# Two-layer graph kernel: x-transpose PSUM bank, work split for the beta·W2 vector, and per-engine issue order

A Trainium2 kernel in raw Bass, reviewed for correctness before it was run.

## The reference

~~~python
import numpy as np
import jax
import jax.numpy as jnp
def _softmax(x, axis=-1):
    return jax.nn.softmax(x, axis=axis)
def _gelu(x):
    return jax.nn.gelu(x, approximate=True)
def _silu(x):
    return jax.nn.silu(x)
def _sigmoid(x):
    return jax.nn.sigmoid(x)
def _layernorm(x, axis=-1, eps=1e-5):
    m = jnp.mean(x, axis=axis, keepdims=True)
    v = jnp.var(x, axis=axis, keepdims=True)
    return (x - m) / jnp.sqrt(v + eps)
def _scatter_add(tgt, idx, src, axis=0):
    return tgt.at[idx].add(src)
def _segment_sum(src, seg, n):
    return jax.ops.segment_sum(src, seg, n)
kernel_name = 'mk_adj_resnorm_d2_adj_512_f27567'
def setup_inputs(seed: int = 0):
    np.random.seed(seed)
    _w = jnp.asarray
    def _rec_inputs():
        import jax
        import jax.numpy as jnp
        _gk = jax.random.key(seed)
        x = -0.0003929 + 0.9999 * jax.random.normal(jax.random.fold_in(_gk, 1), (128, 128, 512), jnp.float32)
        _w = (1.0 + jnp.arange(128, dtype=jnp.float32)) ** -0.5
        _w = _w / _w.mean()
        _pij = jnp.clip(0.0625 * _w[:, None] * _w[None, :], 0.0, 1.0)
        _a = jax.random.uniform(jax.random.fold_in(_gk, 2), (128, 128, 128)) < _pij
        _a = jnp.logical_or(_a, jnp.eye(128, dtype=bool))
        _af = _a.astype(jnp.float32)
        _af = _af * jax.random.uniform(jax.random.fold_in(_gk, 3), (128, 128, 128), jnp.float32, 0.05, 1)
        adj = _af
        return x, adj
    x, adj = _rec_inputs()
    def _L0_gnn_setup():
        import jax, jax.numpy as jnp
        import numpy as np
        EPS = 1e-06
        key = jax.random.key(seed)
        k1, k2, k3 = jax.random.split(key, 3)
        B, N, F, O = (8, 4096, 512, 512)
        x = jax.random.normal(k1, (B, N, F), dtype=jnp.float32)
        adj = jax.random.uniform(k2, (B, N, N), dtype=jnp.float32)
        W = jax.random.normal(k3, (O, 2 * F), dtype=jnp.float32) * (1.0 / np.sqrt(2 * F))
        return {'x': x, 'adj': adj, 'W': W}
    _L0_gnn_all = _L0_gnn_setup()
    _L0_gnn_in = {k: v for k, v in _L0_gnn_all.items() if k in ('W', )}
    del _L0_gnn_all
    def _L1_gnn_setup():
        import jax, jax.numpy as jnp
        import numpy as np
        EPS_LN = 1e-05
        def hypergraph_conv(x, adj, W, b):
            N, C, _ = adj.shape
            H = (adj != 0).astype(x.dtype)
            w = adj.reshape(N, -1)[:, :C]
            xw = jnp.einsum('ncd,hd->nch', x, W)
            Dn = jnp.einsum('nce,ne->nc', H, w)
            Dn = jnp.where(Dn > 0, 1.0 / Dn, 0.0)
            Be = H.sum(axis=1)
            Be = jnp.where(Be > 0, 1.0 / Be, 0.0)
            m = Be[:, :, None] * jnp.einsum('nce,nch->neh', H, xw)
            out = Dn[:, :, None] * jnp.einsum('nce,neh->nch', H, m)
            return out + b
        def layer_norm(x, g, b):
            mu = jnp.mean(x, axis=-1, keepdims=True)
            var = jnp.var(x, axis=-1, keepdims=True)
            return (x - mu) * jax.lax.rsqrt(var + EPS_LN) * g + b
        key = jax.random.key(seed)
        ks = jax.random.split(key, 4)
        N, C, Din, Dh, Dout = (16, 1024, 512, 1024, 512)
        x = jax.random.normal(ks[0], (N, C, Din), dtype=jnp.float32)
        adj = jax.random.uniform(ks[1], (N, C, C), dtype=jnp.float32, minval=0.1, maxval=1.0)
        W1 = jax.random.normal(ks[2], (Dh, Din), dtype=jnp.float32) * (1.0 / np.sqrt(Din))
        b1 = jnp.zeros((Dh,), dtype=jnp.float32)
        gamma = jnp.ones((Dh,), dtype=jnp.float32)
        beta = jnp.zeros((Dh,), dtype=jnp.float32)
        W2 = jax.random.normal(ks[3], (Dout, Dh), dtype=jnp.float32) * (1.0 / np.sqrt(Dh))
        b2 = jnp.zeros((Dout,), dtype=jnp.float32)
        return {'x': x, 'adj': adj, 'W1': W1, 'b1': b1, 'gamma': gamma, 'beta': beta, 'W2': W2, 'b2': b2}
    _L1_gnn_all = _L1_gnn_setup()
    _L1_gnn_in = {k: v for k, v in _L1_gnn_all.items() if k in ('W1', 'b1', 'gamma', 'beta', 'W2', 'b2', )}
    del _L1_gnn_all
    return {
        "x": x,
        "adj": adj,
        "L0_gnn_W": _L0_gnn_in["W"],
        "L1_gnn_W1": _L1_gnn_in["W1"],
        "L1_gnn_b1": _L1_gnn_in["b1"],
        "L1_gnn_gamma": _L1_gnn_in["gamma"],
        "L1_gnn_beta": _L1_gnn_in["beta"],
        "L1_gnn_W2": _L1_gnn_in["W2"],
        "L1_gnn_b2": _L1_gnn_in["b2"],
    }
def reference(x, adj, L0_gnn_W, L1_gnn_W1, L1_gnn_b1, L1_gnn_gamma, L1_gnn_beta, L1_gnn_W2, L1_gnn_b2):
    import jax
    import jax.numpy as jnp
    def _L0_gnn_ref(x, adj, W):
        import jax, jax.numpy as jnp
        import numpy as np
        EPS = 1e-06
        deg = jnp.sum(adj, axis=-1, keepdims=True)
        agg = jnp.einsum('bij,bjf->bif', adj, x) / jnp.maximum(deg, EPS)
        cat = jnp.concatenate([x, agg], axis=2)
        out = jnp.einsum('bnf,of->bno', cat, W)
        return jax.nn.relu(out)
    def _L1_gnn_ref(x, adj, W1, b1, gamma, beta, W2, b2):
        import jax, jax.numpy as jnp
        import numpy as np
        EPS_LN = 1e-05
        def hypergraph_conv(x, adj, W, b):
            N, C, _ = adj.shape
            H = (adj != 0).astype(x.dtype)
            w = adj.reshape(N, -1)[:, :C]
            xw = jnp.einsum('ncd,hd->nch', x, W)
            Dn = jnp.einsum('nce,ne->nc', H, w)
            Dn = jnp.where(Dn > 0, 1.0 / Dn, 0.0)
            Be = H.sum(axis=1)
            Be = jnp.where(Be > 0, 1.0 / Be, 0.0)
            m = Be[:, :, None] * jnp.einsum('nce,nch->neh', H, xw)
            out = Dn[:, :, None] * jnp.einsum('nce,neh->nch', H, m)
            return out + b
        def layer_norm(x, g, b):
            mu = jnp.mean(x, axis=-1, keepdims=True)
            var = jnp.var(x, axis=-1, keepdims=True)
            return (x - mu) * jax.lax.rsqrt(var + EPS_LN) * g + b
        h = jax.nn.relu(hypergraph_conv(x, adj, W1, b1))
        h = layer_norm(h, gamma, beta)
        y = hypergraph_conv(h, adj, W2, b2)
        return y + x
    x = _layernorm(x + _L0_gnn_ref(x, adj, L0_gnn_W), axis=-1)
    x = _layernorm(x + _L1_gnn_ref(x, adj, L1_gnn_W1, L1_gnn_b1, L1_gnn_gamma, L1_gnn_beta, L1_gnn_W2, L1_gnn_b2), axis=-1)
    return x
_drawn_inputs = setup_inputs
def setup_inputs(seed=0):
    import zlib
    import numpy as np
    out = dict(_drawn_inputs(seed))
    spreads = {'L1_gnn_b1': (0.0, 0.1),
     'L1_gnn_gamma': (1.0, 0.2),
     'L1_gnn_beta': (0.0, 0.1),
     'L1_gnn_b2': (0.0, 0.1)}
    factors = {}
    for name, (base, spread) in spreads.items():
        noise = np.random.default_rng([zlib.crc32(name.encode()), seed]).standard_normal(out[name].shape)
        drawn = base * np.exp(spread * noise) if base else spread * noise
        out[name] = jnp.asarray(drawn.astype(out[name].dtype))
    for name, factor in factors.items():
        out[name] = (out[name] * factor).astype(out[name].dtype)
    return out
~~~

## The kernel before

This version passed the check below.

Parts that the change does not touch are left out, as marked.

~~~python
from contextlib import ExitStack
import concourse.bass as bass
from concourse import mybir
P = 128
BANK = 512
ALU = mybir.AluOpType
ACT = mybir.ActivationFunctionType
F32 = mybir.dt.float32
F32R = mybir.dt.float32r
F16 = mybir.dt.float16
AX_X = mybir.AxisListType.X
DEG_EPS = 1e-6
LN_EPS = 1e-5
PART_SCALE = 256.0
TINY = 1.1754944e-38
def later(g, n):
    return not isinstance(g, int) or g >= n
def within(g, graphs):
    return not isinstance(g, int) or g < graphs
def loads(g, p):
    return (g - p) * 8 + 16
def two_layer_graph_kernel(nc, x, adj, W0, W1, b1, gamma, beta, W2, b2, out):
    GRAPHS, NODES, D = x.shape
    DH = W1.shape[0]
    KD = D // P
    KH = DH // P
    K0 = 2 * KD
    HALVES = DH // BANK
    ADJ_AHEAD, X_AHEAD = 4, 3
    assert NODES == P and D == BANK and DH == 2 * BANK and GRAPHS % 2 == 0 and GRAPHS >= 8
    with ExitStack() as ctx:
        def sb(name, shape, dt=F32):
            return ctx.enter_context(nc.sbuf_tensor(name, shape, dt))
        def sem(name):
            return ctx.enter_context(nc.semaphore(name))
# ... lines 36 to 99 left out
        def bank(name):
            return ctx.enter_context(nc.psum_tensor(name, [P, BANK], F32))
        l0_ps = bank("l0_ps")
        h_ps = [bank("h_ps0"), bank("h_ps1")]
        y_ps = bank("y_ps")
        adj_ps = bank("adj_ps")
        gx_ps = bank("gx_ps")
        gz_ps = [bank("gz_ps0"), bank("gz_ps1")]
        agg_ps, xt_ps = h_ps[0], gz_ps[1]
        w0_loaded = [sem("w0_loaded0"), sem("w0_loaded1")]
        w1_loaded = [sem("w1_loaded0"), sem("w1_loaded1")]
        w2_loaded = [sem("w2_loaded0"), sem("w2_loaded1")]
        gamma_loaded, beta_loaded, bias_loaded = sem("gamma_loaded"), sem("beta_loaded"), sem("bias_loaded")
        consts, ident_made = sem("consts"), sem("ident_made")
        gamma_transposed, gamma_copied = sem("gamma_transposed"), sem("gamma_copied")
        wT_ready, w_hi_done, w_lo_done = sem("wT_ready"), sem("w_hi_done"), sem("w_lo_done")
        v_summed, v_spread, v_ready, v_copied = sem("v_summed"), sem("v_spread"), sem("v_ready"), sem("v_copied")
        x_loaded = [sem("x_loaded0"), sem("x_loaded1")]
        adj_loaded = [sem("adj_loaded0"), sem("adj_loaded1")]
        stored = [sem("stored0"), sem("stored1")]
        deg_summed, deg_guarded, deg_inverted = sem("deg_summed"), sem("deg_guarded"), sem("deg_inverted")
        adj_normed = sem("adj_normed")
        adj_transposed, x_transposed = sem("adj_transposed"), sem("x_transposed")
# ... lines 123 to 157 left out
        TURNS = len(group_ps)
# ... lines 159 to 162 left out
        def _(sp):
            def load_adj(g, p):
                if later(g, 2):
                    sp.wait_ge(adj_transposed, g - 1)
                    sp.wait_ge(adj_normed, g - 1)
                sp.dma_start(adj_in[:, p, :], adj[g]).then_inc(adj_loaded[p], 16)
            def load_x(g, p):
                if later(g, 2):
# ... lines 171 to 196 left out
            for n in range(2):
                sp.wait_ge(wT_ready, (n + 1) * K0 // 2)
                c = slice(n * BANK, (n + 1) * BANK)
                sp.dma_start(w2_rows[:, :, c], w2_dram[:, :, c]).then_inc(w2_loaded[n], 16)
            load_adj(2, 0)
            load_adj(3, 1)
# ... lines 203 to 205 left out
            with sp.Fori(2, GRAPHS - ADJ_AHEAD - 2, 2) as i:
                for e in range(2):
                    iteration(i + e if e else i, e)
            for i in range(GRAPHS - ADJ_AHEAD - 2, GRAPHS):
                iteration(i, i % 2)
            sp.wait_ge(stored[0], 8 * GRAPHS)
            sp.wait_ge(stored[1], 8 * GRAPHS)
        @block.gpsimd
        def _(pool):
            pool.dma_start(gamma_rows[:, :], gamma.rearrange("(k p) -> k p", p=P)).then_inc(gamma_loaded, 16)
            pool.dma_start(beta_all[:, :], beta.rearrange("(a n) -> a n", a=1).to_broadcast([P, DH])).then_inc(
                beta_loaded, 16)
            pool.dma_start(b1_all[:, :], b1.rearrange("(a n) -> a n", a=1).to_broadcast([P, DH])).then_inc(
                bias_loaded, 16)
            pool.dma_start(b2_all[:, :], b2.rearrange("(a n) -> a n", a=1).to_broadcast([P, D])).then_inc(
                bias_loaded, 16)
            nc.gpsimd.memset(ident[:, :], 0.0).then_inc(consts, 1)
            nc.gpsimd.memset(ones[:, :], 1.0).then_inc(consts, 1)
            nc.gpsimd.memset(eps_col[:, :], LN_EPS).then_inc(consts, 1)
            nc.gpsimd.memset(eps_scaled[:, :], LN_EPS / PART_SCALE ** 2).then_inc(consts, 1)
            nc.gpsimd.memset(incT_be[:, P + 1:P + 2], 1.0).then_inc(consts, 1)
            pool.wait_ge(consts, 5)
            nc.gpsimd.affine_select(out=ident[:, :], in_=ident[:, :], compare_op=ALU.not_equal, fill=1.0,
                                    base=0, pattern=[[-1, P]], channel_multiplier=1).then_inc(ident_made, 1)
        @block.tensor
        def _(pe):
            def hi_passes(ps, hi, w_hi, w_lo, first):
                for k in range(len(w_hi)):
                    nc.tensor.matmul(ps[:, :], hi[:, k * P:(k + 1) * P], w_hi[k], start=(first and k == 0), stop=False)
                    nc.tensor.matmul(ps[:, :], hi[:, k * P:(k + 1) * P], w_lo[k], start=False, stop=False)
            def lo_passes(ps, lo, w_hi, last):
                for k in range(len(w_hi)):
                    done = nc.tensor.matmul(ps[:, :], lo[:, k * P:(k + 1) * P], w_hi[k], start=False,
                                            stop=(last and k == len(w_hi) - 1))
# ... lines 240 to 247 left out
            def transpose_adj(g, p):
# ... lines 249 to 252 left out
                pe.wait_ge(adj_normed, g + 1)
                nc.tensor.transpose(adj_ps[:, 0:P], adj_in[:, p, :], ident[:, :])
                nc.tensor.transpose(adj_ps[:, P:2 * P], adj_norm[:, :], ident[:, :]).then_inc(adj_transposed, 1)
            def transpose_x(g, p):
                pe.wait_ge(x_loaded[p], loads(g, p))
                if later(g, 1):
                    pe.wait_ge(xT_lo_done, g)
                if later(g, 2):
                    pe.wait_ge(gzT_lo_done[1], g - 1)
                for k in range(KD):
                    last = nc.tensor.transpose(xt_ps[:, k * P:(k + 1) * P], x_in[:, p, k * P:(k + 1) * P], ident[:, :])
                last.then_inc(x_transposed, 1)
            def aggregate_x(g, p):
                pe.wait_ge(x_loaded[p], loads(g, p))
                if later(g, 1):
# ... lines 268 to 276 left out
                pe.wait_ge(inc_be_done, g + 1)
                nc.tensor.matmul(adj_ps[:, 0:P + 2], incT[:, :], incT_be[:, :], start=True, stop=True).then_inc(
                    G_ready, 1)
            def layer0(g):
                if later(g, 1):
                    pe.wait_ge(r0_done, g)
                pe.wait_ge(xT_hi_done, g + 1)
                hi_passes(l0_ps, xT_hi, [w0_hi[:, k, :] for k in range(KD)], [w0_lo[:, k, :] for k in range(KD)], True)
                pe.wait_ge(xT_lo_done, g + 1)
                lo_passes(l0_ps, xT_lo, [w0_hi[:, k, :] for k in range(KD)], False)
                pe.wait_ge(aggT_hi_done, g + 1)
                hi_passes(l0_ps, aggT_hi, [w0_hi[:, k, :] for k in range(KD, K0)],
                          [w0_lo[:, k, :] for k in range(KD, K0)], False)
                pe.wait_ge(aggT_lo_done, g + 1)
                lo_passes(l0_ps, aggT_lo, [w0_hi[:, k, :] for k in range(KD, K0)], True).then_inc(l0_ready, 1)
            def aggregate_x1(g, p):
                if later(g, 1):
                    pe.wait_ge(gxT_lo_done, g)
                pe.wait_ge(G_lo_done, g + 1)
                pe.wait_ge(x1_lo_done, g + 1)
                by_G(gx_ps, x1_hi, x1_lo, p).then_inc(gx_ready, 1)
            def layer1_w1(g):
                if within(g + 1, GRAPHS):
                    pe.wait_ge(aggT_lo_done, g + 2)
                for n in range(HALVES):
# ... lines 302 to 305 left out
                    cols = slice(n * BANK, (n + 1) * BANK)
                    hi_passes(h_ps[n], gxT_hi, [w1_hi[:, k, cols] for k in range(KD)],
                              [w1_lo[:, k, cols] for k in range(KD)], True)
                    if n == 0:
                        pe.wait_ge(gxT_lo_done, g + 1)
                    lo_passes(h_ps[n], gxT_lo, [w1_hi[:, k, cols] for k in range(KD)], True).then_inc(h_ready[n], 1)
            def aggregate_z(g, p):
                for n in range(2):
                    if n == 1 and within(g + 1, GRAPHS):
                        pe.wait_ge(xT_lo_done, g + 2)
                    if later(g, 1):
                        pe.wait_ge(gzT_lo_done[n], g)
                    pe.wait_ge(z_hi_done, g * 2 + (n + 1))
                    pe.wait_ge(z_lo_done, g * 2 + (n + 1))
                    cols = slice(n * BANK, (n + 1) * BANK)
                    by_G(gz_ps[n], z_hi[:, cols], z_lo[:, cols], p).then_inc(gz_ready[n], 1)
            def layer1_w2(g):
                if later(g, 1):
                    pe.wait_ge(r1_done, g)
                for n in range(2):
                    ks = range(n * KH // 2, (n + 1) * KH // 2)
                    cols = slice(n * BANK, (n + 1) * BANK)
                    pe.wait_ge(gzT_hi_done[n], g + 1)
                    hi_passes(y_ps, gzT_hi[:, cols], [w2_hi[:, k, :] for k in ks], [w2_lo[:, k, :] for k in ks], n == 0)
                    pe.wait_ge(gzT_lo_done[n], g + 1)
                    done = lo_passes(y_ps, gzT_lo[:, cols], [w2_hi[:, k, :] for k in ks], n == 1)
                done.then_inc(y_ready, 1)
            def transpose_weights(first, end):
                for n in range(first, end):
                    rows, o0, k, _, _ = groups[n]
                    if n in group_loaded:
                        pe.wait_ge(group_loaded[n], 16)
                    if n >= TURNS:
                        pe.wait_ge(w_lo_done, n - TURNS + 1)
                    for o in range(4):
                        last = nc.tensor.transpose(group_ps[n % TURNS][:, o * P:(o + 1) * P],
                                                   rows[:, o0 + o, k * P:(k + 1) * P], ident[:, :])
                    last.then_inc(wT_ready, 1)
            pe.wait_ge(ident_made, 1)
            pe.wait_ge(gamma_loaded, 16)
            nc.tensor.transpose(l0_ps[:, 0:KH], gamma_rows[:, :], ident[0:KH, 0:KH]).then_inc(gamma_transposed, 1)
            transpose_adj(0, 0)
            transpose_x(0, 0)
            transpose_weights(0, W1_AT)
            aggregate_x(0, 0)
            transpose_adj(1, 1)
            transpose_weights(W1_AT, W2_AT)
            pe.wait_ge(gamma_copied, 1)
            pe.wait_ge(w_lo_done, W1_AT)
            layer0(0)
            aggregate_x(1, 1)
            transpose_weights(W2_AT, len(groups))
            pe.wait_ge(v_spread, KD)
            pe.wait_ge(w_lo_done, len(groups))
            for k in range(KD):
                last = nc.tensor.matmul(y_ps[:, k * P:(k + 1) * P], ones[:, :], v_diag[:, k, :], start=True, stop=True)
            last.then_inc(v_ready, 1)
            aggregate_x1(0, 0)
            transpose_x(1, 1)
            transpose_adj(2, 0)
            layer1_w1(0)
            pe.wait_ge(v_copied, 1)
            def iteration(i, e):
                if within(i + 1, GRAPHS):
                    layer0(i + 1)
                if within(i + 2, GRAPHS):
                    aggregate_x(i + 2, e)
                aggregate_z(i, e)
                layer1_w2(i)
                if within(i + 1, GRAPHS):
                    aggregate_x1(i + 1, 1 - e)
                if within(i + 2, GRAPHS):
                    transpose_x(i + 2, e)
                if within(i + 3, GRAPHS):
                    transpose_adj(i + 3, 1 - e)
                if within(i + 1, GRAPHS):
                    layer1_w1(i + 1)
            iteration(0, 0)
            iteration(1, 1)
# ... lines 385 to 390 left out
        def _(act):
            def relu(g, n):
                act.wait_ge(h_biased[n], g + 1)
                c = slice(n * BANK, (n + 1) * BANK)
                nc.scalar.activation(h[:, c], h[:, c], ACT.Relu).then_inc(h_relued[n], 1)
            def root_h(g):
                act.wait_ge(mvh_done, g + 1)
                if later(g, 1):
                    act.wait_ge(nbh_done, g)
                    act.wait_ge(z_done, g * 2)
                nc.scalar.activation(sdh[:, 0:1], mvh[:, 1:2], ACT.Sqrt, bias=eps_scaled[:, :],
                                     scale=PART_SCALE ** -2).then_inc(sdh_done, 1)
            def z_high(g):
                act.wait_ge(nbh_done, g + 1)
                for n in range(2):
                    if later(g, 1):
                        act.wait_ge(gz_ready[n], g)
                    c = slice(n * BANK, (n + 1) * BANK)
                    nc.scalar.activation(z_hi[:, c], h[:, c], ACT.Identity, bias=nbh[:, :], scale=sdh[:, 1:2]).then_inc(
                        z_hi_done, 1)
            def gzT_high(g):
                for n in range(2):
                    act.wait_ge(gz_ready[n], g + 1)
                    if later(g, 1):
                        act.wait_ge(y_ready, g)
                    c = slice(n * BANK, (n + 1) * BANK)
                    nc.scalar.activation(gzT_hi[:, c], gz_ps[n][:, :], ACT.Identity).then_inc(gzT_hi_done[n], 1)
            def root0(g):
                act.wait_ge(mv0_done, g + 1)
                nc.scalar.activation(sd0[:, 0:1], mv0[:, 1:2], ACT.Sqrt, bias=eps_col[:, :]).then_inc(sd0_done, 1)
            def x1_high(g, p):
                act.wait_ge(x1_done, g + 1)
                if later(g, 1):
                    act.wait_ge(gx_ready, g)
                nc.scalar.activation(x1_hi[:, :], x1[:, p, :], ACT.Identity, scale=PART_SCALE).then_inc(x1_hi_done, 1)
            def G_high(g, p):
                act.wait_ge(G_ready, g + 1)
                if later(g, 2):
                    act.wait_ge(gz_ready[1], g - 1)
                nc.scalar.activation(G_hi[:, p, :], adj_ps[:, 0:P], ACT.Identity, scale=PART_SCALE).then_inc(
                    G_hi_done, 1)
            def xT_high(g):
                act.wait_ge(x_transposed, g + 1)
                if later(g, 1):
                    act.wait_ge(l0_ready, g)
                nc.scalar.activation(xT_hi[:, :], xt_ps[:, :], ACT.Identity).then_inc(xT_hi_done, 1)
            def gxT_high(g):
                act.wait_ge(gx_ready, g + 1)
                if later(g, 1):
                    act.wait_ge(h_ready[1], g)
                nc.scalar.activation(gxT_hi[:, :], gx_ps[:, :], ACT.Identity).then_inc(gxT_hi_done, 1)
            def aggT_high(g):
                act.wait_ge(agg_ready, g + 1)
                if later(g, 1):
                    act.wait_ge(l0_ready, g)
                nc.scalar.activation(aggT_hi[:, :], agg_ps[:, :], ACT.Identity).then_inc(aggT_hi_done, 1)
            def root1(g):
                act.wait_ge(mv1_done, g + 1)
                nc.scalar.activation(sd1[:, 0:1], mv1[:, 1:2], ACT.Sqrt, bias=eps_col[:, :]).then_inc(sd1_done, 1)
            def normalise_out(g, p):
                act.wait_ge(nb1_done, g + 1)
                if later(g, 2):
                    act.wait_ge(stored[p], loads(g, p) - 16)
                nc.scalar.activation(y_out[:, p, :], r1[:, :], ACT.Identity, bias=nb1[:, :], scale=sd1[:, 1:2]).then_inc(
                    y_done, 1)
            def weights_high(first, end):
                for n in range(first, end):
                    _, _, k, hi, _ = groups[n]
                    act.wait_ge(wT_ready, n + 1)
                    if n >= W2_AT:
                        nc.scalar.activation(hi, group_ps[n % TURNS][:, :], ACT.Identity,
                                             scale=gamma_cols[:, k:k + 1]).then_inc(w_hi_done, 1)
                    else:
                        nc.scalar.activation(hi, group_ps[n % TURNS][:, :], ACT.Identity).then_inc(w_hi_done, 1)
            act.wait_ge(consts, 5)
            xT_high(0)
            weights_high(0, W1_AT)
            aggT_high(0)
            G_high(0, 0)
            weights_high(W1_AT, W2_AT)
            aggT_high(1)
            root0(0)
            act.wait_ge(gamma_copied, 1)
            weights_high(W2_AT, len(groups))
            x1_high(0, 0)
            G_high(1, 1)
            gxT_high(0)
            xT_high(1)
            relu(0, 0)
            def iteration(i, e):
                relu(i, 1)
                root_h(i)
                z_high(i)
                if within(i + 2, GRAPHS):
                    aggT_high(i + 2)
                gzT_high(i)
                if within(i + 1, GRAPHS):
                    root0(i + 1)
                if within(i + 2, GRAPHS):
                    G_high(i + 2, e)
                if within(i + 1, GRAPHS):
                    x1_high(i + 1, 1 - e)
                    gxT_high(i + 1)
                if within(i + 2, GRAPHS):
                    xT_high(i + 2)
                root1(i)
                normalise_out(i, e)
                if within(i + 1, GRAPHS):
                    relu(i + 1, 0)
            iteration(0, 0)
            iteration(1, 1)
            with act.Fori(2, GRAPHS - 4, 2) as i:
                for e in range(2):
                    iteration(i + e if e else i, e)
            for i in range(GRAPHS - 4, GRAPHS):
                iteration(i, i % 2)
        @block.vector
        def _(dve):
            def normalise_adj(g, p, h_stats=None):
                dve.wait_ge(adj_loaded[p], loads(g, p))
                if h_stats is not None:
                    dve.wait_ge(sth_done, h_stats * 2 + 2)
                nc.vector.reduce_sum(deg[:, 0:1], adj_in[:, p, :], axis=AX_X).then_inc(deg_summed, 1)
                if h_stats is not None:
                    aggregate_h()
                dve.wait_ge(deg_summed, g + 1)
                nc.vector.tensor_scalar_max(deg[:, 1:2], deg[:, 0:1], DEG_EPS).then_inc(deg_guarded, 1)
                dve.wait_ge(deg_guarded, g + 1)
                nc.vector.reciprocal(deg[:, 2:3], deg[:, 1:2]).then_inc(deg_inverted, 1)
            def scale_adj(g, p):
                if later(g, 1):
                    dve.wait_ge(adj_transposed, g)
                dve.wait_ge(deg_inverted, g + 1)
                nc.vector.tensor_scalar_mul(adj_norm[:, :], adj_in[:, p, :], deg[:, 2:3]).then_inc(adj_normed, 1)
            def incidence(g):
                dve.wait_ge(adj_transposed, g + 1)
                if later(g, 1):
                    dve.wait_ge(agg_ready, g)
                    dve.wait_ge(G_ready, g)
                nc.vector.tensor_scalar(incT[:, :], adj_ps[:, 0:P], 0.0, 0.0, ALU.not_equal, ALU.add,
                                        accum_out=count[:, 0:1]).then_inc(inc_made, 1)
                nc.vector.tensor_copy(adjT_norm[:, :], adj_ps[:, P:2 * P]).then_inc(adjT_done, 1)
                nc.vector.tensor_copy(incT_be[:, P:P + 1], adj_ps[:, 0:1]).then_inc(w_col_done, 1)
# ... lines 534 to 538 left out
                nc.vector.tensor_scalar_mul(incT_be[:, 0:P], incT[:, :], count[:, 2:3]).then_inc(inc_be_done, 1)
            def copy_G(g, p):
                dve.wait_ge(G_hi_done, g + 1)
                if later(g, 2):
                    dve.wait_ge(gz_ready[1], g - 1)
                nc.vector.scalar_tensor_tensor(out=G_lo[:, p, :], in0=adj_ps[:, 0:P], scalar=PART_SCALE,
                                               in1=G_hi[:, p, :], op0=ALU.mult, op1=ALU.subtract).then_inc(
                    G_lo_done, 1)
                if later(g, 1):
                    dve.wait_ge(dq_done, g)
                nc.vector.tensor_copy(dsum[:, :], adj_ps[:, P:P + 2]).then_inc(dsum_done, 1)
            def degrees(g, p):
                dve.wait_ge(dsum_done, g + 1)
                nc.vector.tensor_scalar_max(dcol[:, 0:1], dsum[:, 0:1], TINY).then_inc(d_guarded, 1)
                nc.vector.tensor_scalar(dcol[:, 1:2], dsum[:, 0:1], 0.0, PART_SCALE ** -2, ALU.is_gt,
                                        ALU.mult).then_inc(d_positive, 1)
                dve.wait_ge(d_guarded, g + 1)
                nc.vector.reciprocal(dcol[:, 2:3], dcol[:, 0:1]).then_inc(d_inverted, 1)
                dve.wait_ge(d_positive, g + 1)
                dve.wait_ge(d_inverted, g + 1)
                nc.vector.tensor_tensor(dn[:, p, 0:1], dcol[:, 1:2], dcol[:, 2:3], ALU.mult).then_inc(dn_done, 1)
                dve.wait_ge(dn_done, g + 1)
                nc.vector.scalar_tensor_tensor(out=dn[:, p, 1:2], in0=dn[:, p, 0:1], scalar=PART_SCALE ** 2,
                                               in1=dsum[:, 1:2], op0=ALU.mult, op1=ALU.mult).then_inc(dq_done, 1)
            def xT_low(g):
                dve.wait_ge(xT_hi_done, g + 1)
                nc.vector.tensor_tensor(xT_lo[:, :], xt_ps[:, :], xT_hi[:, :].bitcast(F32), ALU.subtract).then_inc(
                    xT_lo_done, 1)
            def aggT_low(g, stats0=None):
                dve.wait_ge(aggT_hi_done, g + 1)
                if stats0 is not None:
# ... lines 570 to 572 left out
                if stats0 is not None:
                    aggregate0()
            def gxT_low(g, stats1=None):
                dve.wait_ge(gxT_hi_done, g + 1)
                if stats1 is not None:
                    dve.wait_ge(st1_done, stats1 + 1)
                nc.vector.tensor_tensor(gxT_lo[:, :], gx_ps[:, :], gxT_hi[:, :].bitcast(F32),
                                        ALU.subtract).then_inc(gxT_lo_done, 1)
                if stats1 is not None:
                    aggregate1()
            def gzT_low(g):
                for n in range(2):
                    dve.wait_ge(gzT_hi_done[n], g + 1)
                    c = slice(n * BANK, (n + 1) * BANK)
                    nc.vector.tensor_tensor(gzT_lo[:, c], gz_ps[n][:, :], gzT_hi[:, c].bitcast(F32),
                                            ALU.subtract).then_inc(gzT_lo_done[n], 1)
            def residual0(g, p):
                dve.wait_ge(l0_ready, g + 1)
                if later(g, 1):
                    dve.wait_ge(x1_done, g)
                nc.vector.scalar_tensor_tensor(out=r0[:, :], in0=l0_ps[:, :], scalar=0.0, in1=x_in[:, p, :],
                                               op0=ALU.max, op1=ALU.add).then_inc(r0_done, 1)
                dve.wait_ge(r0_done, g + 1)
                nc.vector.bn_stats(st0[:, :], r0[:, :]).then_inc(st0_done, 1)
            def aggregate0():
                nc.vector.bn_aggr(mv0[:, :], st0[:, :]).then_inc(mv0_done, 1)
            def normalise_x1(g, p):
                dve.wait_ge(sd0_done, g + 1)
                nc.vector.reciprocal(sd0[:, 1:2], sd0[:, 0:1]).then_inc(rs0_done, 1)
# ... lines 602 to 604 left out
                nc.vector.tensor_scalar(x1[:, p, :], r0[:, :], mv0[:, 0:1], sd0[:, 1:2], ALU.subtract,
                                        ALU.mult).then_inc(x1_done, 1)
            def x1_low(g, p):
                dve.wait_ge(x1_hi_done, g + 1)
                nc.vector.scalar_tensor_tensor(out=x1_lo[:, :], in0=x1[:, p, :], scalar=PART_SCALE, in1=x1_hi[:, :],
                                               op0=ALU.mult, op1=ALU.subtract).then_inc(x1_lo_done, 1)
            def z_low(g):
                for n in range(2):
# ... lines 613 to 616 left out
                    nc.vector.tensor_scalar(z[:, c], h[:, c], mvh[:, 0:1], sdh[:, 1:2], ALU.subtract,
                                            ALU.mult).then_inc(z_done, 1)
                for n in range(2):
                    c = slice(n * BANK, (n + 1) * BANK)
                    dve.wait_ge(z_done, g * 2 + 2)
                    dve.wait_ge(z_hi_done, g * 2 + (n + 1))
                    nc.vector.tensor_tensor(z_lo[:, c], z[:, c], z_hi[:, c], ALU.subtract).then_inc(z_lo_done, 1)
            def bias_h(g, p, n):
                dve.wait_ge(h_ready[n], g + 1)
                dve.wait_ge(dn_done, g + 1)
# ... lines 627 to 630 left out
                nc.vector.scalar_tensor_tensor(out=h[:, c], in0=h_ps[n][:, :], scalar=dn[:, p, 0:1], in1=b1_all[:, c],
                                               op0=ALU.mult, op1=ALU.add).then_inc(h_biased[n], 1)
            def stats_h(g, n):
                dve.wait_ge(h_relued[n], g + 1)
                nc.vector.bn_stats(sth[:, n, :], h[:, n * BANK:(n + 1) * BANK]).then_inc(sth_done, 1)
            def aggregate_h():
                nc.vector.bn_aggr(mvh[:, :], sth[:, :, :].rearrange("p a b -> p (a b)")).then_inc(mvh_done, 1)
            def scales_h(g):
# ... lines 639 to 641 left out
                nc.vector.scalar_tensor_tensor(out=nbh[:, :], in0=mvh[:, 0:1], scalar=-1.0, in1=sdh[:, 1:2],
                                               op0=ALU.mult, op1=ALU.mult).then_inc(nbh_done, 1)
            def base(g, p):
                dve.wait_ge(dq_done, g + 1)
                if later(g, 1):
                    dve.wait_ge(base_done, g)
                nc.vector.scalar_tensor_tensor(out=bias_y[:, :], in0=v_all[:, :], scalar=dn[:, p, 1:2], in1=b2_all[:, :],
                                               op0=ALU.mult, op1=ALU.add).then_inc(bias_done, 1)
                dve.wait_ge(bias_done, g + 1)
                dve.wait_ge(x1_done, g + 1)
                if later(g, 1):
                    dve.wait_ge(r1_done, g)
                nc.vector.scalar_tensor_tensor(out=base_y[:, :], in0=x1[:, p, :], scalar=2.0, in1=bias_y[:, :],
                                               op0=ALU.mult, op1=ALU.add).then_inc(base_done, 1)
            def residual1(g, p):
                dve.wait_ge(y_ready, g + 1)
                dve.wait_ge(base_done, g + 1)
                if later(g, 1):
                    dve.wait_ge(y_done, g)
                nc.vector.scalar_tensor_tensor(out=r1[:, :], in0=y_ps[:, :], scalar=dn[:, p, 0:1], in1=base_y[:, :],
                                               op0=ALU.mult, op1=ALU.add).then_inc(r1_done, 1)
                dve.wait_ge(r1_done, g + 1)
                nc.vector.bn_stats(st1[:, :], r1[:, :]).then_inc(st1_done, 1)
            def aggregate1():
                nc.vector.bn_aggr(mv1[:, :], st1[:, :]).then_inc(mv1_done, 1)
            def scales1(g):
# ... lines 668 to 670 left out
                nc.vector.scalar_tensor_tensor(out=nb1[:, :], in0=mv1[:, 0:1], scalar=-1.0, in1=sd1[:, 1:2],
                                               op0=ALU.mult, op1=ALU.mult).then_inc(nb1_done, 1)
            def weights_low(first, end):
                for n in range(first, end):
                    _, _, k, hi, lo = groups[n]
                    dve.wait_ge(w_hi_done, n + 1)
                    if n >= W2_AT:
                        nc.vector.scalar_tensor_tensor(out=lo, in0=group_ps[n % TURNS][:, :],
                                                       scalar=gamma_cols[:, k:k + 1], in1=hi.bitcast(F32),
                                                       op0=ALU.mult, op1=ALU.subtract).then_inc(w_lo_done, 1)
                    else:
                        nc.vector.tensor_tensor(lo, group_ps[n % TURNS][:, :], hi.bitcast(F32),
                                                ALU.subtract).then_inc(w_lo_done, 1)
            normalise_adj(0, 0)
            scale_adj(0, 0)
            dve.wait_ge(gamma_transposed, 1)
            nc.vector.tensor_copy(gamma_cols[:, :], l0_ps[:, 0:KH]).then_inc(gamma_copied, 1)
            dve.wait_ge(consts, 5)
            incidence(0)
            xT_low(0)
            weights_low(0, W1_AT)
            normalise_adj(1, 1)
            scale_adj(1, 1)
            aggT_low(0)
            copy_G(0, 0)
            degrees(0, 0)
            incidence(1)
            weights_low(W1_AT, W2_AT)
            normalise_adj(2, 0)
            scale_adj(2, 0)
            residual0(0, 0)
            aggT_low(1, stats0=0)
            dve.wait_ge(beta_loaded, 16)
            dve.wait_ge(w2_loaded[0], 16)
            dve.wait_ge(w2_loaded[1], 16)
            dve.wait_ge(wT_ready, W2_AT)
            for k in range(KD):
                nc.vector.tensor_tensor_reduce(out=stage_b[:, k * DH:(k + 1) * DH], in0=w2_rows[:, k, :],
                                               in1=beta_all[:, :], scale=1.0, scalar=0.0, op0=ALU.mult, op1=ALU.add,
                                               accum_out=v_cols[:, k:k + 1]).then_inc(v_summed, 1)
            weights_low(W2_AT, len(groups))
            dve.wait_ge(v_summed, KD)
            dve.wait_ge(ident_made, 1)
            for k in range(KD):
                nc.vector.tensor_scalar_mul(v_diag[:, k, :], ident[:, :], v_cols[:, k:k + 1]).then_inc(v_spread, 1)
            normalise_x1(0, 0)
            x1_low(0, 0)
            copy_G(1, 1)
            dve.wait_ge(v_ready, 1)
            nc.vector.tensor_copy(v_all[:, :], y_ps[:, :]).then_inc(v_copied, 1)
            gxT_low(0)
            xT_low(1)
            incidence(2)
            degrees(1, 1)
            dve.wait_ge(v_copied, 1)
            dve.wait_ge(bias_loaded, 32)
            bias_h(0, 0, 0)
            stats_h(0, 0)
            def iteration(i, e):
                bias_h(i, e, 1)
                stats_h(i, 1)
                if within(i + 3, GRAPHS):
                    normalise_adj(i + 3, 1 - e, h_stats=i)
                else:
                    dve.wait_ge(sth_done, i * 2 + 2)
                    aggregate_h()
                scales_h(i)
                z_low(i)
                if within(i + 3, GRAPHS):
                    scale_adj(i + 3, 1 - e)
                if within(i + 1, GRAPHS):
                    residual0(i + 1, 1 - e)
                if within(i + 2, GRAPHS):
                    aggT_low(i + 2, stats0=i + 1)
                elif within(i + 1, GRAPHS):
                    dve.wait_ge(st0_done, i + 2)
                    aggregate0()
                gzT_low(i)
                if within(i + 1, GRAPHS):
                    normalise_x1(i + 1, 1 - e)
                if within(i + 2, GRAPHS):
                    copy_G(i + 2, e)
                if within(i + 1, GRAPHS):
                    x1_low(i + 1, 1 - e)
                base(i, e)
                residual1(i, e)
                if within(i + 1, GRAPHS):
                    gxT_low(i + 1, stats1=i)
                else:
                    dve.wait_ge(st1_done, i + 1)
                    aggregate1()
                if within(i + 2, GRAPHS):
                    xT_low(i + 2)
                if within(i + 3, GRAPHS):
                    incidence(i + 3)
                scales1(i)
                if within(i + 2, GRAPHS):
                    degrees(i + 2, e)
                if within(i + 1, GRAPHS):
                    bias_h(i + 1, 1 - e, 0)
                    stats_h(i + 1, 0)
# ... lines 772 to 778 left out
_INS = ["x", "adj", "L0_gnn_W", "L1_gnn_W1", "L1_gnn_b1", "L1_gnn_gamma", "L1_gnn_beta", "L1_gnn_W2", "L1_gnn_b2"]
def kernel(**inputs):
# ... lines 781 to 785 left out
    for name in _INS:
        a = np.ascontiguousarray(inputs[name])
        arrays[f"in_{name}"] = a
        args.append(nc.dram_tensor(f"in_{name}", a.shape, mybir.dt.from_np(a.dtype), kind="ExternalInput").ap())
    out = nc.dram_tensor("out_0", inputs["x"].shape, F32, kind="ExternalOutput").ap()
# ... lines 791 to 794 left out
~~~

## The change

The change shortens stalls between engines. The x transposes move into the `gx_ps` bank, so they can be issued before the second-layer matmul instead of waiting on `gz_ps[1]`. The one-off beta·W2 vector leaves VectorE: GpSimd forms the products and ScalarE sums them through its accumulator. The last low-part passes of layer 1's second matmul become `layer1_w2_rest`, and degree sums, adjacency scaling and x splits are reordered so that each engine finds ready work.

~~~diff
--- before.py
+++ after.py
@@ -104,16 +104,17 @@
         y_ps = bank("y_ps")
         adj_ps = bank("adj_ps")
         gx_ps = bank("gx_ps")
         gz_ps = [bank("gz_ps0"), bank("gz_ps1")]
-        agg_ps, xt_ps = h_ps[0], gz_ps[1]
+        agg_ps, xt_ps = h_ps[0], gx_ps
         w0_loaded = [sem("w0_loaded0"), sem("w0_loaded1")]
         w1_loaded = [sem("w1_loaded0"), sem("w1_loaded1")]
         w2_loaded = [sem("w2_loaded0"), sem("w2_loaded1")]
         gamma_loaded, beta_loaded, bias_loaded = sem("gamma_loaded"), sem("beta_loaded"), sem("bias_loaded")
         consts, ident_made = sem("consts"), sem("ident_made")
         gamma_transposed, gamma_copied = sem("gamma_transposed"), sem("gamma_copied")
         wT_ready, w_hi_done, w_lo_done = sem("wT_ready"), sem("w_hi_done"), sem("w_lo_done")
+        v_product_done = sem("v_product_done")
         v_summed, v_spread, v_ready, v_copied = sem("v_summed"), sem("v_spread"), sem("v_ready"), sem("v_copied")
         x_loaded = [sem("x_loaded0"), sem("x_loaded1")]
         adj_loaded = [sem("adj_loaded0"), sem("adj_loaded1")]
         stored = [sem("stored0"), sem("stored1")]
@@ -211,23 +212,30 @@
             sp.wait_ge(stored[0], 8 * GRAPHS)
             sp.wait_ge(stored[1], 8 * GRAPHS)
         @block.gpsimd
         def _(pool):
-            pool.dma_start(gamma_rows[:, :], gamma.rearrange("(k p) -> k p", p=P)).then_inc(gamma_loaded, 16)
-            pool.dma_start(beta_all[:, :], beta.rearrange("(a n) -> a n", a=1).to_broadcast([P, DH])).then_inc(
-                beta_loaded, 16)
-            pool.dma_start(b1_all[:, :], b1.rearrange("(a n) -> a n", a=1).to_broadcast([P, DH])).then_inc(
-                bias_loaded, 16)
-            pool.dma_start(b2_all[:, :], b2.rearrange("(a n) -> a n", a=1).to_broadcast([P, D])).then_inc(
-                bias_loaded, 16)
             nc.gpsimd.memset(ident[:, :], 0.0).then_inc(consts, 1)
             nc.gpsimd.memset(ones[:, :], 1.0).then_inc(consts, 1)
             nc.gpsimd.memset(eps_col[:, :], LN_EPS).then_inc(consts, 1)
             nc.gpsimd.memset(eps_scaled[:, :], LN_EPS / PART_SCALE ** 2).then_inc(consts, 1)
             nc.gpsimd.memset(incT_be[:, P + 1:P + 2], 1.0).then_inc(consts, 1)
             pool.wait_ge(consts, 5)
             nc.gpsimd.affine_select(out=ident[:, :], in_=ident[:, :], compare_op=ALU.not_equal, fill=1.0,
                                     base=0, pattern=[[-1, P]], channel_multiplier=1).then_inc(ident_made, 1)
+            pool.dma_start(gamma_rows[:, :], gamma.rearrange("(k p) -> k p", p=P)).then_inc(gamma_loaded, 16)
+            pool.dma_start(beta_all[:, :], beta.rearrange("(a n) -> a n", a=1).to_broadcast([P, DH])).then_inc(
+                beta_loaded, 16)
+            pool.dma_start(b1_all[:, :], b1.rearrange("(a n) -> a n", a=1).to_broadcast([P, DH])).then_inc(
+                bias_loaded, 16)
+            pool.dma_start(b2_all[:, :], b2.rearrange("(a n) -> a n", a=1).to_broadcast([P, D])).then_inc(
+                bias_loaded, 16)
+            pool.wait_ge(beta_loaded, 16)
+            pool.wait_ge(w2_loaded[0], 16)
+            pool.wait_ge(w2_loaded[1], 16)
+            pool.wait_ge(wT_ready, W2_AT)
+            for k in range(KD):
+                nc.gpsimd.tensor_tensor(stage_b[:, k * DH:(k + 1) * DH], w2_rows[:, k, :], beta_all[:, :],
+                                        ALU.mult).then_inc(v_product_done, 1)
         @block.tensor
         def _(pe):
             def hi_passes(ps, hi, w_hi, w_lo, first):
                 for k in range(len(w_hi)):
@@ -257,9 +265,9 @@
                 pe.wait_ge(x_loaded[p], loads(g, p))
                 if later(g, 1):
                     pe.wait_ge(xT_lo_done, g)
                 if later(g, 2):
-                    pe.wait_ge(gzT_lo_done[1], g - 1)
+                    pe.wait_ge(gxT_lo_done, g - 1)
                 for k in range(KD):
                     last = nc.tensor.transpose(xt_ps[:, k * P:(k + 1) * P], x_in[:, p, k * P:(k + 1) * P], ident[:, :])
                 last.then_inc(x_transposed, 1)
             def aggregate_x(g, p):
@@ -281,18 +289,20 @@
                 if later(g, 1):
                     pe.wait_ge(r0_done, g)
                 pe.wait_ge(xT_hi_done, g + 1)
                 hi_passes(l0_ps, xT_hi, [w0_hi[:, k, :] for k in range(KD)], [w0_lo[:, k, :] for k in range(KD)], True)
-                pe.wait_ge(xT_lo_done, g + 1)
-                lo_passes(l0_ps, xT_lo, [w0_hi[:, k, :] for k in range(KD)], False)
                 pe.wait_ge(aggT_hi_done, g + 1)
                 hi_passes(l0_ps, aggT_hi, [w0_hi[:, k, :] for k in range(KD, K0)],
                           [w0_lo[:, k, :] for k in range(KD, K0)], False)
+                pe.wait_ge(xT_lo_done, g + 1)
+                lo_passes(l0_ps, xT_lo, [w0_hi[:, k, :] for k in range(KD)], False)
                 pe.wait_ge(aggT_lo_done, g + 1)
                 lo_passes(l0_ps, aggT_lo, [w0_hi[:, k, :] for k in range(KD, K0)], True).then_inc(l0_ready, 1)
             def aggregate_x1(g, p):
                 if later(g, 1):
                     pe.wait_ge(gxT_lo_done, g)
+                if within(g + 1, GRAPHS):
+                    pe.wait_ge(xT_lo_done, g + 2)
                 pe.wait_ge(G_lo_done, g + 1)
                 pe.wait_ge(x1_lo_done, g + 1)
                 by_G(gx_ps, x1_hi, x1_lo, p).then_inc(gx_ready, 1)
             def layer1_w1(g):
@@ -310,10 +320,8 @@
                         pe.wait_ge(gxT_lo_done, g + 1)
                     lo_passes(h_ps[n], gxT_lo, [w1_hi[:, k, cols] for k in range(KD)], True).then_inc(h_ready[n], 1)
             def aggregate_z(g, p):
                 for n in range(2):
-                    if n == 1 and within(g + 1, GRAPHS):
-                        pe.wait_ge(xT_lo_done, g + 2)
                     if later(g, 1):
                         pe.wait_ge(gzT_lo_done[n], g)
                     pe.wait_ge(z_hi_done, g * 2 + (n + 1))
                     pe.wait_ge(z_lo_done, g * 2 + (n + 1))
@@ -321,16 +329,21 @@
                     by_G(gz_ps[n], z_hi[:, cols], z_lo[:, cols], p).then_inc(gz_ready[n], 1)
             def layer1_w2(g):
                 if later(g, 1):
                     pe.wait_ge(r1_done, g)
+                else:
+                    pe.wait_ge(v_copied, 1)
                 for n in range(2):
                     ks = range(n * KH // 2, (n + 1) * KH // 2)
-                    cols = slice(n * BANK, (n + 1) * BANK)
                     pe.wait_ge(gzT_hi_done[n], g + 1)
-                    hi_passes(y_ps, gzT_hi[:, cols], [w2_hi[:, k, :] for k in ks], [w2_lo[:, k, :] for k in ks], n == 0)
-                    pe.wait_ge(gzT_lo_done[n], g + 1)
-                    done = lo_passes(y_ps, gzT_lo[:, cols], [w2_hi[:, k, :] for k in ks], n == 1)
-                done.then_inc(y_ready, 1)
+                    hi_passes(y_ps, gzT_hi[:, n * BANK:(n + 1) * BANK], [w2_hi[:, k, :] for k in ks],
+                              [w2_lo[:, k, :] for k in ks], n == 0)
+                pe.wait_ge(gzT_lo_done[0], g + 1)
+                lo_passes(y_ps, gzT_lo[:, 0:BANK], [w2_hi[:, k, :] for k in range(KH // 2)], False)
+            def layer1_w2_rest(g):
+                pe.wait_ge(gzT_lo_done[1], g + 1)
+                lo_passes(y_ps, gzT_lo[:, BANK:DH], [w2_hi[:, k, :] for k in range(KH // 2, KH)], True).then_inc(
+                    y_ready, 1)
             def transpose_weights(first, end):
                 for n in range(first, end):
                     rows, o0, k, _, _ = groups[n]
                     if n in group_loaded:
@@ -341,42 +354,42 @@
                         last = nc.tensor.transpose(group_ps[n % TURNS][:, o * P:(o + 1) * P],
                                                    rows[:, o0 + o, k * P:(k + 1) * P], ident[:, :])
                     last.then_inc(wT_ready, 1)
             pe.wait_ge(ident_made, 1)
-            pe.wait_ge(gamma_loaded, 16)
-            nc.tensor.transpose(l0_ps[:, 0:KH], gamma_rows[:, :], ident[0:KH, 0:KH]).then_inc(gamma_transposed, 1)
             transpose_adj(0, 0)
             transpose_x(0, 0)
             transpose_weights(0, W1_AT)
+            pe.wait_ge(gamma_loaded, 16)
+            nc.tensor.transpose(l0_ps[:, 0:KH], gamma_rows[:, :], ident[0:KH, 0:KH]).then_inc(gamma_transposed, 1)
             aggregate_x(0, 0)
             transpose_adj(1, 1)
             transpose_weights(W1_AT, W2_AT)
             pe.wait_ge(gamma_copied, 1)
             pe.wait_ge(w_lo_done, W1_AT)
             layer0(0)
             aggregate_x(1, 1)
             transpose_weights(W2_AT, len(groups))
+            transpose_x(1, 1)
+            aggregate_x1(0, 0)
+            transpose_adj(2, 0)
+            pe.wait_ge(w_lo_done, len(groups))
+            layer1_w1(0)
             pe.wait_ge(v_spread, KD)
-            pe.wait_ge(w_lo_done, len(groups))
             for k in range(KD):
                 last = nc.tensor.matmul(y_ps[:, k * P:(k + 1) * P], ones[:, :], v_diag[:, k, :], start=True, stop=True)
             last.then_inc(v_ready, 1)
-            aggregate_x1(0, 0)
-            transpose_x(1, 1)
-            transpose_adj(2, 0)
-            layer1_w1(0)
-            pe.wait_ge(v_copied, 1)
             def iteration(i, e):
                 if within(i + 1, GRAPHS):
                     layer0(i + 1)
                 if within(i + 2, GRAPHS):
                     aggregate_x(i + 2, e)
                 aggregate_z(i, e)
-                layer1_w2(i)
-                if within(i + 1, GRAPHS):
-                    aggregate_x1(i + 1, 1 - e)
                 if within(i + 2, GRAPHS):
                     transpose_x(i + 2, e)
+                layer1_w2(i)
+                if within(i + 1, GRAPHS):
+                    aggregate_x1(i + 1, 1 - e)
+                layer1_w2_rest(i)
                 if within(i + 3, GRAPHS):
                     transpose_adj(i + 3, 1 - e)
                 if within(i + 1, GRAPHS):
                     layer1_w1(i + 1)
@@ -473,27 +486,31 @@
             act.wait_ge(gamma_copied, 1)
             weights_high(W2_AT, len(groups))
             x1_high(0, 0)
             G_high(1, 1)
+            xT_high(1)
             gxT_high(0)
-            xT_high(1)
             relu(0, 0)
+            for k in range(KD):
+                act.wait_ge(v_product_done, k + 1)
+                nc.scalar.activation(stage_b[:, k * DH:(k + 1) * DH], stage_b[:, k * DH:(k + 1) * DH], ACT.Identity,
+                                     accum_out=v_cols[:, k:k + 1]).then_inc(v_summed, 1)
             def iteration(i, e):
                 relu(i, 1)
                 root_h(i)
                 z_high(i)
                 if within(i + 2, GRAPHS):
                     aggT_high(i + 2)
                 gzT_high(i)
+                if within(i + 2, GRAPHS):
+                    xT_high(i + 2)
                 if within(i + 1, GRAPHS):
                     root0(i + 1)
                 if within(i + 2, GRAPHS):
                     G_high(i + 2, e)
                 if within(i + 1, GRAPHS):
                     x1_high(i + 1, 1 - e)
                     gxT_high(i + 1)
-                if within(i + 2, GRAPHS):
-                    xT_high(i + 2)
                 root1(i)
                 normalise_out(i, e)
                 if within(i + 1, GRAPHS):
                     relu(i + 1, 0)
@@ -505,17 +522,18 @@
             for i in range(GRAPHS - 4, GRAPHS):
                 iteration(i, i % 2)
         @block.vector
         def _(dve):
-            def normalise_adj(g, p, h_stats=None):
+            def sum_adj(g, p):
                 dve.wait_ge(adj_loaded[p], loads(g, p))
+                nc.vector.reduce_sum(deg[:, 0:1], adj_in[:, p, :], axis=AX_X).then_inc(deg_summed, 1)
+            def invert_deg(g, h_stats=None):
+                dve.wait_ge(deg_summed, g + 1)
                 if h_stats is not None:
                     dve.wait_ge(sth_done, h_stats * 2 + 2)
-                nc.vector.reduce_sum(deg[:, 0:1], adj_in[:, p, :], axis=AX_X).then_inc(deg_summed, 1)
+                nc.vector.tensor_scalar_max(deg[:, 1:2], deg[:, 0:1], DEG_EPS).then_inc(deg_guarded, 1)
                 if h_stats is not None:
                     aggregate_h()
-                dve.wait_ge(deg_summed, g + 1)
-                nc.vector.tensor_scalar_max(deg[:, 1:2], deg[:, 0:1], DEG_EPS).then_inc(deg_guarded, 1)
                 dve.wait_ge(deg_guarded, g + 1)
                 nc.vector.reciprocal(deg[:, 2:3], deg[:, 1:2]).then_inc(deg_inverted, 1)
             def scale_adj(g, p):
                 if later(g, 1):
@@ -680,65 +698,59 @@
                                                        op0=ALU.mult, op1=ALU.subtract).then_inc(w_lo_done, 1)
                     else:
                         nc.vector.tensor_tensor(lo, group_ps[n % TURNS][:, :], hi.bitcast(F32),
                                                 ALU.subtract).then_inc(w_lo_done, 1)
-            normalise_adj(0, 0)
+            sum_adj(0, 0)
+            invert_deg(0)
             scale_adj(0, 0)
-            dve.wait_ge(gamma_transposed, 1)
-            nc.vector.tensor_copy(gamma_cols[:, :], l0_ps[:, 0:KH]).then_inc(gamma_copied, 1)
             dve.wait_ge(consts, 5)
             incidence(0)
             xT_low(0)
             weights_low(0, W1_AT)
-            normalise_adj(1, 1)
+            sum_adj(1, 1)
+            invert_deg(1)
             scale_adj(1, 1)
             aggT_low(0)
             copy_G(0, 0)
+            dve.wait_ge(gamma_transposed, 1)
+            nc.vector.tensor_copy(gamma_cols[:, :], l0_ps[:, 0:KH]).then_inc(gamma_copied, 1)
             degrees(0, 0)
             incidence(1)
             weights_low(W1_AT, W2_AT)
-            normalise_adj(2, 0)
+            sum_adj(2, 0)
+            invert_deg(2)
             scale_adj(2, 0)
             residual0(0, 0)
             aggT_low(1, stats0=0)
-            dve.wait_ge(beta_loaded, 16)
-            dve.wait_ge(w2_loaded[0], 16)
-            dve.wait_ge(w2_loaded[1], 16)
-            dve.wait_ge(wT_ready, W2_AT)
-            for k in range(KD):
-                nc.vector.tensor_tensor_reduce(out=stage_b[:, k * DH:(k + 1) * DH], in0=w2_rows[:, k, :],
-                                               in1=beta_all[:, :], scale=1.0, scalar=0.0, op0=ALU.mult, op1=ALU.add,
-                                               accum_out=v_cols[:, k:k + 1]).then_inc(v_summed, 1)
             weights_low(W2_AT, len(groups))
+            normalise_x1(0, 0)
+            x1_low(0, 0)
+            copy_G(1, 1)
+            xT_low(1)
+            gxT_low(0)
+            incidence(2)
+            degrees(1, 1)
+            dve.wait_ge(bias_loaded, 32)
+            bias_h(0, 0, 0)
+            stats_h(0, 0)
             dve.wait_ge(v_summed, KD)
             dve.wait_ge(ident_made, 1)
             for k in range(KD):
                 nc.vector.tensor_scalar_mul(v_diag[:, k, :], ident[:, :], v_cols[:, k:k + 1]).then_inc(v_spread, 1)
-            normalise_x1(0, 0)
-            x1_low(0, 0)
-            copy_G(1, 1)
             dve.wait_ge(v_ready, 1)
             nc.vector.tensor_copy(v_all[:, :], y_ps[:, :]).then_inc(v_copied, 1)
-            gxT_low(0)
-            xT_low(1)
-            incidence(2)
-            degrees(1, 1)
-            dve.wait_ge(v_copied, 1)
-            dve.wait_ge(bias_loaded, 32)
-            bias_h(0, 0, 0)
-            stats_h(0, 0)
             def iteration(i, e):
                 bias_h(i, e, 1)
+                if within(i + 3, GRAPHS):
+                    sum_adj(i + 3, 1 - e)
                 stats_h(i, 1)
                 if within(i + 3, GRAPHS):
-                    normalise_adj(i + 3, 1 - e, h_stats=i)
+                    invert_deg(i + 3, h_stats=i)
                 else:
                     dve.wait_ge(sth_done, i * 2 + 2)
                     aggregate_h()
                 scales_h(i)
                 z_low(i)
-                if within(i + 3, GRAPHS):
-                    scale_adj(i + 3, 1 - e)
                 if within(i + 1, GRAPHS):
                     residual0(i + 1, 1 - e)
                 if within(i + 2, GRAPHS):
                     aggT_low(i + 2, stats0=i + 1)
@@ -748,20 +760,21 @@
                 gzT_low(i)
                 if within(i + 1, GRAPHS):
                     normalise_x1(i + 1, 1 - e)
                 if within(i + 2, GRAPHS):
+                    xT_low(i + 2)
                     copy_G(i + 2, e)
                 if within(i + 1, GRAPHS):
                     x1_low(i + 1, 1 - e)
                 base(i, e)
+                if within(i + 3, GRAPHS):
+                    scale_adj(i + 3, 1 - e)
                 residual1(i, e)
                 if within(i + 1, GRAPHS):
                     gxT_low(i + 1, stats1=i)
                 else:
                     dve.wait_ge(st1_done, i + 1)
                     aggregate1()
-                if within(i + 2, GRAPHS):
-                    xT_low(i + 2)
                 if within(i + 3, GRAPHS):
                     incidence(i + 3)
                 scales1(i)
                 if within(i + 2, GRAPHS):
~~~

## The check

The check is the build for the chip, then a run in the instruction-level simulator with its race detector on. The run must end, and the outputs must be finite and agree with the reference within bounds. The ways it can end:

A. it passes
B. a data race: two accesses to the same memory (SBUF, PSUM or DRAM) that nothing orders, a PSUM bank conflict among them
C. a semaphore race: a wait that different increments can meet, or an increment or clear that is not ordered with a wait and can change what the wait sees
D. deadlock or hang: instructions wait on each other for ever, whether the build finds the cycle, the simulator stops, or the run times out
E. NaN or inf turns up in an output or on the way
F. wrong values: finite, but they differ from the reference by more than the check allows
G. a read of memory that was never written or still holds another tile's data, or an access out of bounds
H. the build refuses the kernel: no space, an operand or instruction that the hardware rules do not allow, or a check of the builder such as low-precision accumulation
I. the chip stops the program with an error

## The review, before the run

**Bank `gx_ps`, now shared by x transposes (X) and G·x1 (G).** PE order is X0, X1, G0, then X(i+2), G(i+1) per trip.
- X(g) waits `xT_lo_done, g`, which drains X(g-1), and `gxT_lo_done, g - 1`, which drains G(g-2). X2 therefore needs one `gxT_low`, which is G0.
- G(g) waits `xT_lo_done, g + 2`, which drains X(g+1), and `gxT_lo_done, g`.
- Each DVE low pass waits for the matching ACT high pass, so both readers are covered. On the last graph `within(g + 1, GRAPHS)` drops the wait: there is no X(GRAPHS), and G(GRAPHS-2) already waited for X(GRAPHS-1).
- Removing the `n == 1` wait from `aggregate_z` is right, because `gz_ps[1]` no longer holds X.

**Least trusted: `group_ps`.** Its definition is left out. X0 is followed at once by `transpose_weights(0, W1_AT)`, and `transpose_x(1, 1)` now precedes `pe.wait_ge(w_lo_done, len(groups))`. If `gx_ps` were among the weight-transpose banks, PE would overwrite X0 while ACT and DVE read it. The old kernel's order permits `h_ps[1]`, `y_ps`, `gx_ps` and `gz_ps[0]` in that list. Every other use of `gx_ps` was re-guarded and the wait was moved deliberately, which suggests `gx_ps` is not in it. No shown line proves that.

**Steady-state cycle check, trip i.**
- `transpose_x(i+2)` needs only DVE work of trip i-1.
- `aggregate_x1(i+1)` needs `xT_low(i+2)`, `copy_G(i+1)` and `x1_low(i+1)`. All precede `residual1(i)` on DVE, and ACT reaches `xT_high(i+2)` before `root0(i+1)`.
- `layer1_w2_rest(i)` then gives `y_ready` for `residual1(i)`.
- `scale_adj(i+3)` comes before `residual1(i)`, so `transpose_adj(i+3)` and `incidence(i+3)` are satisfied. No cycle.

**Prologue.** DVE runs `copy_G(1,1)`, `xT_low(1)`, `gxT_low(0)`, `incidence(2)`. PE runs X1, G0, `transpose_adj(2,0)`, `layer1_w1(0)`, and ACT runs `xT_high(1)` before `gxT_high(0)`; the three orders agree. `bias_h(0,0,0)`, which `relu(0,0)` waits for, gets its `h_ready[0]` before PE blocks on `v_spread`, so the later v work cannot deadlock.

**Vector v.**
- GpSimd waits `wT_ready, W2_AT` before overwriting `stage_b`, so PE's reads of the W1 rows are done. It also waits both `w2_loaded` and `beta_loaded`.
- Four increments of `v_product_done` meet ACT's `k + 1`; four of `v_summed` meet DVE's `KD`.
- All GpSimd operands are SBUF, as the PSUM page of the Trainium skill requires.
- The sum order differs slightly, with no numerical risk.

**`y_ps`.** The weight groups are drained by `w_lo_done, len(groups)`. The v matmuls come next, and `layer1_w2(0)` waits `v_copied`. The accumulation stays open across `aggregate_x1`, which writes another bank, so its `start` clears nothing here. The passes cover hi k 0–7, lo 0–3, then lo 4–7, with one start and one stop.

**`v_all` read on DVE.** The direct `dve.wait_ge(v_copied, 1)` is gone. Before `base(0)`, DVE waits on its own later increment (`deg_summed`, 4) and on `h_relued[1]`, which follows `h_biased[1]`. With in-order completion the copy is finished.

**`deg` and `adj_norm`.** Column 0 is rewritten after `deg_guarded` was waited on. Column 2 is rewritten after `incidence` has seen the transpose that followed `scale_adj`. `adj_norm` keeps its `adj_transposed, g` wait.

**gamma.** `l0_ps` is written after the first weight groups, copied after `copy_G(0,0)`, and `layer0(0)` still waits `gamma_copied`. ACT waits it too, and DVE's `weights_low` is covered through `w_hi_done`.

**Layer 0 order.** `first=True` stays on the first pass and stop on the last; the four waits remain.

**xT, gzT and gxT buffers.** Rewrites still wait on `l0_ready`, `y_ready` and `h_ready[1]`.

**Semaphores and build.** Each new wait has one producer. Shapes match, and an accumulator output on ACTIVATE is a documented feature.

Chances: A 0.68, B 0.20, C 0.01, D 0.04, E 0.01, F 0.02, G 0.01, H 0.02, I 0.01.
Forecast: A.

## The result

The version passed the check.

## Why

The pass means the build, the simulated run, the race detector and the comparison found nothing. No earlier try or run with a part left out is shown. The reasons below come from reading the code, and every "would" is not run.

**Bank `gx_ps`.** It now holds x transposes and G·x1 products in turn.
- `transpose_x(g)` waits `pe.wait_ge(xT_lo_done, g)` and `pe.wait_ge(gxT_lo_done, g - 1)`. On trip i it handles graph i+2, so the second wait is i+1. That means the products of graphs 0 to i have been read, and graph i's product is the last one written.
- `aggregate_x1(g)` waits `pe.wait_ge(xT_lo_done, g + 2)`, so the transpose of graph g+1 has been read.
- VectorE's low passes wait for ScalarE's high passes (`xT_hi_done`, `gxT_hi_done`), so one low-pass count covers both readers.
- Without the new `g + 2` wait, the first product could overwrite graph 1's transpose while ScalarE or VectorE was still reading it. In the loop `x1_low(i + 1)` follows `xT_low(i + 2)` on VectorE, so with in-order completion the `x1_lo_done` wait already comes after that read.

**The reorder that this wait requires.** In the prologue, ScalarE runs `xT_high(1)` and then `gxT_high(0)`. In the old order `gxT_high(0)` came first.
- It would wait on `gx_ready` from `aggregate_x1(0, 0)`, which waits on `xT_lo_done` reaching 2.
- That needs `xT_low(1)`, which needs `xT_high(1)`, still behind it in ScalarE's queue. This would be a deadlock.
- VectorE has the same trap in the loop, had `xT_low(i + 2)` stayed behind `gxT_low(i + 1, stats1=i)`. It now runs ahead of `copy_G(i + 2, e)`.

**The late v work.** PE issues `layer1_w1(0)` before `pe.wait_ge(v_spread, KD)`.
- VectorE reaches its `v_summed` wait only after `stats_h(0, 0)`, which needs `h_ready[0]` from that matmul.
- The old PE order, v matmuls first, would deadlock against the new VectorE order.
- `pe.wait_ge(w_lo_done, len(groups))` still stands before `layer1_w1(0)` and the v matmuls.

**`stage_b` and counts.** GpSimd waits `wT_ready, W2_AT` before writing. Four `v_product_done` increments meet ScalarE's `k + 1`, and four `v_summed` meet `KD`.

**`y_ps`.** `layer1_w2(0)` waits `v_copied`, and later graphs wait `r1_done`.
- The accumulation starts in the first high pass and stops in `layer1_w2_rest`, which alone increments `y_ready`.
- `gzT_high` waits `y_ready` before a rewrite and `gzT_low` follows it, so the held-back pass still reads its own `gzT_lo`.
- Incrementing `y_ready` at the end of `layer1_w2` would have released a partial sum to `residual1`. The rewrite of `gzT_lo` would still have been held by the next graph's `gz_ready`, which PE increments after the held-back pass.

**`v_all`.** VectorE's own `v_copied` wait is gone. Before `base(0, 0)`, VectorE waits for `deg_summed` to reach 4. Prologue sums give 3, and `sum_adj` on the first trip, issued after the copy, gives the fourth.

**Not settled.** The members of `group_ps` are in left-out lines. X0 is followed by weight transposes whose first round has no shown wait on its readers, so `gx_ps` in that list would be a race. The clean detector run speaks against it. The waits inside `load_x` are not shown, nor is any speed gain.

## On a chip

The `v_all` read now rests on VectorE finishing work in order; the Vector engine page of the Trainium skill says one intervening op already removes the stale read it measured, and the code has many in between, so the risk looks small. The accuracy of the split matmuls and of ScalarE's accumulated sum on silicon, and whether the new order is faster, rest on nothing shown.

## The review in hindsight

The forecast was right. The deciding step was writing out PE's order for the shared bank, "X0, X1, G0, then X(i+2), G(i+1) per trip", and matching each wait value to the last user. The second was checking that the three engines' prologue orders agree, because the new `g + 2` wait makes that order matter.

One statement is too narrow: "`transpose_x(i+2)` needs only DVE work of trip i-1". The function also begins with `pe.wait_ge(x_loaded[p], loads(g, p))`, so it depends on SP's load as well, and SP has its own waits. That did no harm here, since the transpose already stood behind the same wait in `aggregate_x`.

The 0.20 for a race came from the unseen `group_ps`. That doubt was fair on the lines given and was stated as unproved.

## What to carry to other kernels

When two uses of a PSUM bank are paired differently, write the new sequence of users in the issuing engine's order and check that each wait value covers the last reader of the last user. Then follow every new wait back through the other engines' queues, since a reader left in its old place can sit behind the instruction that waits for it. When an accumulation is split into two calls, check that the ready increment moves with the last pass and that buffers the held-back pass reads are still released by that increment.
